# A change to a kernel

A Trainium2 kernel in raw Bass. Each change is traced through the code before it is run; then its result is given, and at the end why.

## The inputs

From the reference program:

~~~python
kernel_name = 'mk_flamingo_gated_d1_seqx_r4_3a1bd9'
~~~

The reference program's inputs, by name, type and shape:

~~~text
x: float32 [16, 256, 256]
ctx_1024: float32 [16, 77, 256]
g_xattn: float32 [1]
g_ffn: float32 [1]
L0_xattn_gamma_media: float32 [256]
L0_xattn_beta_media: float32 [256]
L0_xattn_gamma_lat: float32 [256]
L0_xattn_beta_lat: float32 [256]
L0_xattn_Wq: float32 [256, 1024]
L0_xattn_bq: float32 [1024]
L0_xattn_Wkv: float32 [256, 2048]
L0_xattn_bkv: float32 [2048]
L0_xattn_Wo: float32 [1024, 256]
L0_xattn_bo: float32 [256]
L0_ffn_router_weight: float32 [8, 256]
L0_ffn_correction_bias: float32 [8]
L0_ffn_w_gate: float32 [8, 256, 128]
L0_ffn_w_up: float32 [8, 256, 128]
L0_ffn_w_down: float32 [8, 128, 256]
L0_ffn_sw_gate: float32 [256, 128]
L0_ffn_sw_up: float32 [256, 128]
L0_ffn_sw_down: float32 [128, 256]
~~~

## The kernel

This version passes the check below. Parts that the changes do not touch are left out, as marked.

~~~python
from contextlib import ExitStack
import concourse.bass as bass
from concourse import mybir
F32 = mybir.dt.float32
F32R = mybir.dt.float32r
ALU = mybir.AluOpType
ACT = mybir.ActivationFunctionType
AX = mybir.AxisListType
P = 128
EPS = 1e-5
BATCH, TOK, DIM = 16, 256, 256
MEDIA = 77
HEADS, DH = 8, 128
INNER = HEADS * DH
KEYS = TOK + MEDIA
KPAD = KEYS + 1
FC = DIM // P
TT = TOK // P
STEPS = BATCH * HEADS
VGROUPS = 6
VG_AT = {7: 0, 0: 1, 1: 2, 2: 3, 3: 4, 4: 5}
SCALE = float(DH) ** -0.5
EXP, I = 8, 128
UNITS = 3
UN = (4, 4, 1)
UE = (0, 4, 8)
RAW = 3 * FC * INNER + HEADS * DIM
GU = 2 * (EXP + 1) * I + EXP
RAW_DMAS = 14
PAIRS = BATCH
def _wait(engine, sem, n):
    if not isinstance(n, int) or n > 0:
        engine.wait_ge(sem, n)
def _live(n, end):
    return not isinstance(n, int) or 0 <= n < end
def attention(nc, t, x_all, ident, raw, load_ffn):
    with ExitStack() as ctx:
        def sb(name, shape, dt=F32):
            return ctx.enter_context(nc.sbuf_tensor(name, shape, dt))
        def ps(name, shape):
            return ctx.enter_context(nc.psum_tensor(name, shape, F32))
        def sem(name):
            return ctx.enter_context(nc.semaphore(name))
        QO, KVO, OO = 0, FC * INNER, 3 * FC * INNER
        WN = OO + HEADS * DIM
# ... lines 46 to 53 left out
        def wq(w, c, h):
            return piece(w, 0)[:, c, h * DH:(h + 1) * DH]
        def wk(w, c, h):
            return piece(w, 1)[:, c, h * DH:(h + 1) * DH]
        def wv(w, c, half):
            return piece(w, 2)[:, c, half * 512:(half + 1) * 512]
        def wo(w, h):
            return piece(w, 3)[:, h, :]
        VR = 4 * FC + 3 * HEADS
# ... lines 63 to 102 left out
        vec_in, media_in = sem("vec_in"), sem("media_in")
# ... lines 104 to 120 left out
        def _(sp):
            x_tiles = t["x"].rearrange("b (i p) d -> p (b i) d", p=P)
            sp.dma_start(x_all[:, 0:TT, :], x_tiles[:, 0:TT, :]).then_inc(x_in[0], 16)
            sp.dma_start(ctx_in[:, :], t["ctx_1024"][0]).then_inc(media_in, 16)
            row = 0
            for name, rows in (("gamma_lat", FC), ("beta_lat", FC), ("gamma_media", FC), ("beta_media", FC),
                               ("bq", HEADS), ("bkv", 2 * HEADS)):
                sp.dma_start(vec_rows[row:row + rows, :],
                             t["L0_xattn_" + name].rearrange("(r p) -> r p", p=P)).then_inc(rows_in, 16)
                row += rows
            sp.dma_start(piece(raw, 0), t["L0_xattn_Wq"].rearrange("(c p) n -> p c n", p=P)).then_inc(w_in[0], 16)
            kv = t["L0_xattn_Wkv"].rearrange("(c p) n -> p c n", p=P)
            for n in (1, 2):
                sp.dma_start(piece(raw, n), kv[:, :, (n - 1) * INNER:n * INNER]).then_inc(w_in[n], 16)
            sp.dma_start(piece(raw, 3), t["L0_xattn_Wo"].rearrange("(c p) n -> p c n", p=P)).then_inc(w_in[3], 16)
            for n, (b0, b1) in enumerate(((1, 2), (2, BATCH))):
                sp.dma_start(x_all[:, TT * b0:TT * b1, :], x_tiles[:, TT * b0:TT * b1, :]).then_inc(x_in[n + 1], 16)
            sp.wait_ge(wlo_ready, 4)
            load_ffn(sp)
            with sp.Fori(1, BATCH) as b:
                sp.wait_ge(z_ready, 3 * b)
                sp.dma_start(ctx_in[:, :], t["ctx_1024"][bass.ds(b, 1)].rearrange("o j d -> (o j) d")).then_inc(media_in, 16)
        @block.gpsimd
        def _(pool):
            pool.memset(ident[:, :], 0.0).then_inc(id_ready, 1)
            pool.memset(mhalf[:, :], -0.5).then_inc(half_ready, 1)
            pool.memset(eps3[:, :], EPS).then_inc(half_ready, 1)
            pool.wait_ge(id_ready, 1)
            pool.affine_select(out=ident[:, :], in_=ident[:, :], compare_op=ALU.not_equal, fill=1.0, base=0,
                               pattern=[[-1, P]], channel_multiplier=1).then_inc(id_ready, 1)
            def reciprocal_deviations(b):
                ve, r1, sq, ve2, rr = (rs[:, n, :] for n in range(5))
                pool.wait_ge(stats_ready, 3 * (b + 1))
                _wait(pool, z_ready, 3 * b)
                pool.wait_ge(half_ready, 2)
                var = mv[:, :, 1]
                pool.tensor_tensor(ve, var, eps3[:, :], ALU.add).then_inc(rstd_step, 1)
                pool.wait_ge(rstd_step, 6 * b + 1)
                pool.tensor_tensor(r1, ve, mhalf[:, :], ALU.pow).then_inc(rstd_step, 1)
                pool.wait_ge(rstd_step, 6 * b + 2)
                pool.tensor_tensor(sq, r1, r1, ALU.mult).then_inc(rstd_step, 1)
                pool.wait_ge(rstd_step, 6 * b + 3)
                pool.tensor_tensor(sq, sq, var, ALU.mult).then_inc(rstd_step, 1)
                pool.wait_ge(rstd_step, 6 * b + 4)
                pool.tensor_tensor(ve2, sq, eps3[:, :], ALU.add).then_inc(rstd_step, 1)
                pool.wait_ge(rstd_step, 6 * b + 5)
                pool.tensor_tensor(sq, ve2, mhalf[:, :], ALU.pow).then_inc(rstd_step, 1)
                pool.wait_ge(rstd_step, 6 * b + 6)
                pool.tensor_tensor(rr, r1, sq, ALU.mult).then_inc(rstd_ready, 1)
            def step(b, h):
                s = HEADS * b + h
                pool.wait_ge(rinv_ready, s + 1)
                pool.tensor_tensor(prob[:, h % 2, 0, 0:KEYS], prob[:, h % 2, 0, 0:KEYS],
                                   rinv[:, h % 2, 0:1].to_broadcast([P, KEYS]), ALU.mult).then_inc(norm0_ready, 1)
                if h == 2 and _live(b + 1, BATCH):
                    reciprocal_deviations(b + 1)
                if h == 4:
                    rows = x_all[:, bass.ds(TT * b, TT), :]
                    pool.wait_ge(z_ready, 3 * (b + 1))
                    pool.wait_ge(tg_ready, 2)
                    pool.tensor_tensor(rows, rows, tgbo[:, :].unsqueeze(1).to_broadcast([P, TT, DIM]),
                                       ALU.add).then_inc(xb_ready, 1)
            reciprocal_deviations(0)
            for h in range(HEADS):
                step(0, h)
            with pool.Fori(1, BATCH - 1) as b:
                for h in range(HEADS):
                    step(b, h)
            for h in range(HEADS):
                step(BATCH - 1, h)
# ... lines 191 to 207 left out
            def tokens_hi(b):
                act.wait_ge(tok_scaled, 2 * FC * (b + 1))
                _wait(act, qk_projected, 2 * HEADS * b)
                _wait(act, v_projected, VGROUPS * b)
                act.activation(ln_hi[:, :, :], lnf[:, :, :], ACT.Copy).then_inc(lnhi_ready, 1)
            def k_part(u, par, h):
                act.wait_ge(qk_projected, 2 * u + 1)
                _wait(act, scored, 2 * (u - 1))
                act.activation(k_hi[:, par, :], ps_k[:, 0:KPAD], ACT.Identity,
                               bias=bkv[:, h:h + 1]).then_inc(khi_ready, 1)
            def q_part(u, par, h):
                act.wait_ge(qk_projected, 2 * u + 2)
                act.activation(q_hi[:, par, :], ps_qa[:, 0:TOK], ACT.Identity,
                               bias=bqs[:, h:h + 1]).then_inc(qhi_ready, 1)
# ... lines 222 to 291 left out
            def statistics(b):
                dve.wait_ge(x_in[min(b, 2) if isinstance(b, int) else 2], 16)
                for i in range(TT):
                    dve.bn_stats(stats[:, i, :], x_all[:, bass.ds(TT * b + i, 1), :].rearrange("p o d -> p (o d)"))\
                       .then_inc(bn_ready, 1)
                dve.wait_ge(media_in, 16 * (b + 1))
                dve.bn_stats(stats[0:MEDIA, 2, :], ctx_in[:, :]).then_inc(bn_ready, 1)
            def aggregate(b):
                for i in range(3):
                    rows = P if i < 2 else MEDIA
                    dve.bn_aggr(mv[0:rows, i, :], stats[0:rows, i, :]).then_inc(stats_ready, 1)
            def normalise(b):
                dve.wait_ge(rstd_ready, b + 1)
                _wait(dve, tok_turned, FC * b)
                for i in range(TT):
                    dve.tensor_scalar(z[:, i, :], x_all[:, bass.ds(TT * b + i, 1), :].rearrange("p o d -> p (o d)"),
                                      mv[:, i, 0:1], rs[:, 4, i:i + 1], ALU.subtract, ALU.mult).then_inc(z_ready, 1)
                dve.tensor_scalar(z[0:MEDIA, 2, :], ctx_in[:, :], mv[0:MEDIA, 2, 0:1], rs[0:MEDIA, 1, 2:3],
                                  ALU.subtract, ALU.mult).then_inc(z_ready, 1)
            def tokens_lo(b):
                dve.wait_ge(lnhi_ready, b + 1)
                dve.tensor_tensor(ln_lo[:, :, :], lnf[:, :, :], ln_hi[:, :, :].bitcast(F32),
                                  ALU.subtract).then_inc(lnlo_ready, 1)
# ... lines 315 to 421 left out
            def turn_tokens(b, c):
                pe.wait_ge(z_ready, 3 * (b + 1))
                if c == 0:
                    _wait(pe, vlo_ready, VGROUPS * b)
                else:
                    pe.wait_ge(tok_scaled, 2 * FC * b + 2)
                for i in range(TT):
                    pe.transpose(ps_v[:, i * P:(i + 1) * P], z[:, i, c * P:(c + 1) * P], ident[:, :])
                pe.transpose(ps_v[:, TOK:KEYS], z[0:MEDIA, 2, c * P:(c + 1) * P], ident[0:MEDIA, 0:MEDIA])\
                  .then_inc(tok_turned, 1)
# ... lines 432 to 523 left out
def ffn(nc, t, x_all, ident, raw_gu, raw_down, raw_in):
    with ExitStack() as ctx:
        def sb(name, shape, dt=F32):
            return ctx.enter_context(nc.sbuf_tensor(name, shape, dt))
        def ps(name, shape):
            return ctx.enter_context(nc.psum_tensor(name, shape, F32))
        def sem(name):
            return ctx.enter_context(nc.semaphore(name))
# ... lines 532 to 535 left out
        gf = sb("gf", [P, 1])
        tgf = sb("tgf", [P, 1])
        bias = sb("bias", [P, EXP])
        before = sb("before", [P, EXP, EXP])
        mhalf2 = sb("mhalf2", [P, TT])
        eps2 = sb("eps2", [P, TT])
        stats2 = sb("stats2", [P, TT, 6])
# ... lines 543 to 552 left out
        ft_lo = sb("ft_lo", [P, 2, 512], F32R)
        tl = sb("tl", [P, TT, EXP])
        comb = sb("comb", [P, TT, EXP + 1])
        sig = sb("sig", [P, TT, EXP])
        choice = sb("choice", [P, 2 * TT, 4])
        hl = sb("hl", [P, 2, 2 * TT, 2])
        top = sb("top", [P, 5, 2 * TT])
        pick = sb("pick", [P, 2 * TT])
        cmp_gt = sb("cmp_gt", [P, TT * EXP, EXP])
        cmp_eq = sb("cmp_eq", [P, TT * EXP, EXP])
        rank = sb("rank", [P, TT * EXP])
        wsum = sb("wsum", [P, 3, TT])
        y_out = sb("y_out", [P, 2, DIM])
        ps_g = [ps("ps_g0", [P, 512]), ps("ps_g1", [P, 512])]
        ps_u = [ps("ps_u0", [P, 512]), ps("ps_u1", [P, 512])]
        ps_sh = ps("ps_sh", [P, 512])
        ps_x = ps("ps_x", [P, 512])
        ps_f = ps("ps_f", [P, 512])
        ps_o = ps("ps_o", [P, 512])
        vec_in, ffn_gate, wsplit_hi, wsplit_lo = sem("f_vec_in"), sem("f_gate"), sem("f_wsplit_hi"), sem("f_wsplit_lo")
        masks, half2 = sem("f_masks"), sem("f_half")
        bn2, var_ready, rstep, rstd_ready, z_ready = sem("f_bn"), sem("f_var"), sem("f_rstep"), sem("f_rstd"), sem("f_z")
        x_turned, xthi_ready, xtlo_ready = sem("f_x_turned"), sem("f_xthi"), sem("f_xtlo")
        gu_done = sem("f_gu_done")
        tanh_done, a_done, h_done = sem("f_tanh"), sem("f_a"), sem("f_h")
        logit_tanh, comb_ready, route = sem("f_logit_tanh"), sem("f_comb"), sem("f_route")
        f_ready, f_turned, fthi_ready, ftlo_ready = sem("f_f"), sem("f_turned"), sem("f_fthi"), sem("f_ftlo")
        down_done, y_ready, y_stored = sem("f_down"), sem("f_y"), [sem("f_y_stored0"), sem("f_y_stored1")]
        SLOTS = ((0, 2), (0, 0), (1, 2), (0, 1), (1, 0), (1, 1))
        BANK = {(0, 0): 0, (0, 1): 1, (1, 0): 0, (1, 1): 1}
        DOWN = ((0, 0), (0, 1), (0, 2), (1, 0), (1, 1), (1, 2))
        NU = len(SLOTS)
        WEIGHTED = ((0, 2), (0, 0), (1, 2), (0, 1), (1, 0), (1, 1))
        W0 = 0
        GC = (0, 1024, 2048)
        ROUTE_STEPS = 21
        block = ctx.enter_context(nc.Block())
        @block.sync
        def _(sp):
            sp.dma_start(gf[:, :], t["g_ffn"].unsqueeze(0).to_broadcast([P, 1])).then_inc(vec_in, 16)
            sp.dma_start(bias[:, :], t["L0_ffn_correction_bias"].unsqueeze(0).to_broadcast([P, EXP])).then_inc(vec_in, 16)
            out = t["out"].rearrange("b (i p) d -> b i p d", p=P)
            def store(p):
                for i in range(TT):
                    sp.wait_ge(y_ready, TT * p + i + 1)
                    sp.dma_start(out[bass.ds(p, 1), i].rearrange("o p d -> (o p) d"), y_out[:, i, :]).then_inc(y_stored[i], 16)
            with sp.Fori(0, PAIRS) as p:
                store(p)
            for i in range(TT):
                sp.wait_ge(y_stored[i], 16 * PAIRS)
        @block.gpsimd
        def _(pool):
            pool.memset(mhalf2[:, :], -0.5).then_inc(half2, 1)
            pool.memset(eps2[:, :], EPS).then_inc(half2, 1)
            pool.memset(before[:, :, :], 1.0).then_inc(masks, 1)
            pool.memset(comb[:, :, EXP:EXP + 1], 0.5).then_inc(masks, 1)
            pool.wait_ge(masks, 2)
            pool.affine_select(out=before[:, :, :], in_=before[:, :, :], compare_op=ALU.is_gt, fill=0.0, base=0,
                               pattern=[[1, EXP], [-1, EXP]], channel_multiplier=0).then_inc(masks, 1)
            def reciprocal_deviation(p):
                pool.wait_ge(var_ready, TT * (p + 1))
                _wait(pool, z_ready, TT * p)
                pool.wait_ge(half2, 2)
                pool.tensor_tensor(rstd[:, 0, :], mv2[:, :, 1], eps2[:, :], ALU.add).then_inc(rstep, 1)
                pool.wait_ge(rstep, p + 1)
                pool.tensor_tensor(rstd[:, 1, :], rstd[:, 0, :], mhalf2[:, :], ALU.pow).then_inc(rstd_ready, 1)
            def pair(p, par):
                for n, (i, u) in enumerate(WEIGHTED):
                    pool.wait_ge(h_done, NU * p + n + 1)
                    if n == 0:
                        pool.wait_ge(comb_ready, p + 1)
                        pool.wait_ge(masks, 3)
                    _wait(pool, f_turned, NU * (p - 1) + DOWN.index((i, u)) + 1)
                    e0, ne = UE[u], UN[u]
                    pool.tensor_tensor(act_f[:, i, e0 * I:(e0 + ne) * I].rearrange("p (e i) -> p e i", e=ne),
                                       act_h[:, i, e0 * I:(e0 + ne) * I].rearrange("p (e i) -> p e i", e=ne),
                                       comb[:, i, e0:e0 + ne].unsqueeze(2).to_broadcast([P, ne, I]),
                                       ALU.mult).then_inc(f_ready, 1)
                    if n == 1 and _live(p + 1, PAIRS):
                        reciprocal_deviation(p + 1)
            reciprocal_deviation(0)
            pair(0, 0)
            pair(1, 1)
            with pool.Fori(2, PAIRS - 2, 2) as p:
                pair(p, 0)
                pair(p + 1, 1)
            pair(PAIRS - 2, 0)
            pair(PAIRS - 1, 1)
        def place(p, n):
            return NU * p + n
        @block.scalar
        def _(act):
            act.wait_ge(vec_in, 32)
            act.activation(tgf[:, :], gf[:, :], ACT.Tanh).then_inc(ffn_gate, 1)
            def tokens_hi(p, par):
                act.wait_ge(x_turned, p + 1)
                _wait(act, gu_done, NU * (p - 1))
                act.activation(xt_hi[:, par, :, :].rearrange("p c n -> p (c n)"), ps_x[:, :], ACT.Copy).then_inc(xthi_ready, 1)
            def down_hi(p, n):
                d = place(p, n)
                w = UN[DOWN[n][1]] * I
                act.wait_ge(f_turned, d + 1)
                _wait(act, down_done, d - 1)
                act.activation(ft_hi[:, n % 2, 0:w], ps_f[:, 0:w], ACT.Copy).then_inc(fthi_ready, 1)
            def pair(p, par):
                for n, (i, u) in enumerate(SLOTS):
                    w = UN[u] * I
                    act.wait_ge(gu_done, NU * p + n + 1)
                    _wait(act, a_done, NU * p + n - 1)
                    src = ps_sh if u == 2 else ps_g[BANK[i, u]]
                    act.activation(th[:, n % 2, 0:w], src[:, 0:w], ACT.Tanh, scale=0.5).then_inc(tanh_done, 1)
                    if u == 2:
                        _wait(act, comb_ready, p)
                        act.activation(tl[:, i, :], ps_sh[:, 2 * I:2 * I + EXP], ACT.Tanh, scale=0.5).then_inc(logit_tanh, 1)
                    if _live(p - 1, PAIRS):
                        down_hi(p - 1, n)
                    if n == 4 and _live(p + 1, PAIRS):
                        tokens_hi(p + 1, 1 - par)
            tokens_hi(0, 0)
            act.wait_ge(raw_in, 16 * RAW_DMAS)
            for c0, c1 in ((2048, GU), (0, 1024), (1024, 2048)):
                act.activation(gu_hi[:, :, c0:c1], raw_gu[:, :, c0:c1], ACT.Copy).then_inc(wsplit_hi, 1)
            act.activation(dn_hi[:, :, :], raw_down[:, :, :], ACT.Copy).then_inc(wsplit_hi, 1)
            pair(0, 0)
            pair(1, 1)
            with act.Fori(2, PAIRS - 2, 2) as p:
                pair(p, 0)
                pair(p + 1, 1)
            pair(PAIRS - 2, 0)
            pair(PAIRS - 1, 1)
            for n in range(NU):
                down_hi(PAIRS - 1, n)
        @block.vector
        def _(dve):
            def statistics(p):
                for i in range(TT):
                    dve.bn_stats(stats2[:, i, :], x_all[:, bass.ds(TT * p + i, 1), :].rearrange("p o d -> p (o d)"))\
                       .then_inc(bn2, 1)
            def aggregate(p):
                for i in range(TT):
                    dve.bn_aggr(mv2[:, i, :], stats2[:, i, :]).then_inc(var_ready, 1)
            def normalise(p):
                dve.wait_ge(rstd_ready, p + 1)
                _wait(dve, x_turned, p)
                for i in range(TT):
                    dve.tensor_scalar(z2[:, i, :], x_all[:, bass.ds(TT * p + i, 1), :].rearrange("p o d -> p (o d)"),
                                      mv2[:, i, 0:1], rstd[:, 1, i:i + 1], ALU.subtract, ALU.mult).then_inc(z_ready, 1)
            def tokens_lo(p, par):
                dve.wait_ge(xthi_ready, p + 1)
                dve.tensor_tensor(xt_lo[:, par, :, :].rearrange("p c n -> p (c n)"), ps_x[:, :],
                                  xt_hi[:, par, :, :].rearrange("p c n -> p (c n)").bitcast(F32),
                                  ALU.subtract).then_inc(xtlo_ready, 1)
            def down_lo(p, n):
                d = place(p, n)
                w = UN[DOWN[n][1]] * I
                dve.wait_ge(fthi_ready, d + 1)
                dve.tensor_tensor(ft_lo[:, n % 2, 0:w], ps_f[:, 0:w], ft_hi[:, n % 2, 0:w].bitcast(F32),
                                  ALU.subtract).then_inc(ftlo_ready, 1)
            def output(p, i):
                dve.wait_ge(down_done, place(p, 3 * i + 3))
                _wait(dve, y_stored[i], 16 * p)
                if isinstance(p, int) and p == 0:
                    dve.wait_ge(ffn_gate, 1)
                dve.scalar_tensor_tensor(out=y_out[:, i, :], in0=ps_o[:, 0:DIM], scalar=tgf[:, 0:1],
                                         in1=x_all[:, bass.ds(TT * p + i, 1), :].rearrange("p o d -> p (o d)"),
                                         op0=ALU.mult, op1=ALU.add).then_inc(y_ready, 1)
            def routing(p):
                dve.wait_ge(logit_tanh, TT * (p + 1))
                _wait(dve, f_ready, NU * p)
                if isinstance(p, int) and p == 0:
                    dve.wait_ge(masks, 3)
                    dve.wait_ge(vec_in, 32)
                done = 0
                def link(ins):
                    nonlocal done
                    done += 1
                    ins.then_inc(route, 1)
                    dve.wait_ge(route, ROUTE_STEPS * p + done)
                flat = choice[:, :, :].rearrange("p a b -> p (a b)")
                by_tile = flat.rearrange("p (i e) -> p i e", i=TT)
                link(dve.tensor_scalar(sig[:, :, :], tl[:, :, :], 0.5, 0.5, ALU.mult, ALU.add))
                link(dve.tensor_tensor(by_tile, sig[:, :, :], bias[:, :].unsqueeze(1).to_broadcast([P, TT, EXP]), ALU.add))
                link(dve.tensor_tensor(hl[:, 0], choice[:, :, 0:2], choice[:, :, 2:4], ALU.max))
                link(dve.tensor_tensor(hl[:, 1], choice[:, :, 0:2], choice[:, :, 2:4], ALU.min))
                link(dve.tensor_tensor(top[:, 0], hl[:, 0, :, 0], hl[:, 0, :, 1], ALU.max))
                link(dve.tensor_tensor(top[:, 1], hl[:, 0, :, 0], hl[:, 0, :, 1], ALU.min))
                link(dve.tensor_tensor(top[:, 2], hl[:, 1, :, 0], hl[:, 1, :, 1], ALU.max))
                link(dve.tensor_tensor(top[:, 3], top[:, 1], top[:, 2], ALU.max))
                link(dve.tensor_tensor(top[:, 4], top[:, 0], top[:, 3], ALU.add))
                sums = top[:, 4].rearrange("p (i g) -> p i g", g=2)
                picks = pick[:, :].rearrange("p (i g) -> p i g", g=2)
                link(dve.tensor_tensor(picks[:, :, 0], sums[:, :, 0], sums[:, :, 1], ALU.is_ge))
                link(dve.tensor_tensor(picks[:, :, 1], sums[:, :, 1], sums[:, :, 0], ALU.is_gt))
                link(dve.tensor_tensor(choice[:, :, :], choice[:, :, :], pick[:, :].unsqueeze(2).to_broadcast([P, 2 * TT, 4]), ALU.mult))
                other = by_tile.unsqueeze(2).to_broadcast([P, TT, EXP, EXP])
                own = by_tile.unsqueeze(3).to_broadcast([P, TT, EXP, EXP])
                gt4 = cmp_gt[:, :, :].rearrange("p (i e) f -> p i e f", i=TT)
                eq4 = cmp_eq[:, :, :].rearrange("p (i e) f -> p i e f", i=TT)
                link(dve.tensor_tensor(gt4, other, own, ALU.is_gt))
                link(dve.tensor_tensor(eq4, other, own, ALU.is_equal))
                link(dve.tensor_tensor(eq4, eq4, before[:, :, :].unsqueeze(1).to_broadcast([P, TT, EXP, EXP]), ALU.mult))
                link(dve.tensor_tensor(cmp_gt[:, :, :], cmp_gt[:, :, :], cmp_eq[:, :, :], ALU.add))
                link(dve.tensor_reduce(rank[:, :], cmp_gt[:, :, :], AX.X, ALU.add))
                link(dve.scalar_tensor_tensor(out=sig[:, :, :], in0=rank[:, :].rearrange("p (i e) -> p i e", i=TT), scalar=2.0,
                                              in1=sig[:, :, :], op0=ALU.is_lt, op1=ALU.mult))
                link(dve.tensor_reduce(wsum[:, 0, :], sig[:, :, :], AX.X, ALU.add))
                link(dve.tensor_scalar(wsum[:, 1, :], wsum[:, 0, :], 1e-20, None, ALU.add))
                link(dve.reciprocal(wsum[:, 2, :], wsum[:, 1, :]))
                assert done == ROUTE_STEPS
                dve.scalar_tensor_tensor(out=comb[:, :, 0:EXP], in0=sig[:, :, :], scalar=0.5,
                                         in1=wsum[:, 2, :].unsqueeze(2).to_broadcast([P, TT, EXP]),
                                         op0=ALU.mult, op1=ALU.mult).then_inc(comb_ready, 1)
            def pair(p, par):
                for n, (i, u) in enumerate(SLOTS):
                    w, e0 = UN[u] * I, UE[u]
                    if n == 1 and _live(p + 1, PAIRS):
                        dve.wait_ge(bn2, TT * (p + 2))
                        dve.wait_ge(rstd_ready, p + 1)
                    g_bank = ps_sh[:, 0:w] if u == 2 else ps_g[BANK[i, u]][:, 0:w]
                    u_bank = ps_sh[:, w:2 * w] if u == 2 else ps_u[BANK[i, u]][:, 0:w]
                    dve.wait_ge(tanh_done, NU * p + n + 1)
                    if u == 2:
                        dve.wait_ge(logit_tanh, TT * p + i + 1)
                    _wait(dve, h_done, NU * p + n - 1)
                    dve.scalar_tensor_tensor(out=act_a[:, n % 2, 0:w], in0=th[:, n % 2, 0:w], scalar=1.0, in1=g_bank,
                                             op0=ALU.add, op1=ALU.mult).then_inc(a_done, 1)
                    if n == 1 and _live(p + 1, PAIRS):
                        aggregate(p + 1)
                    dve.wait_ge(a_done, NU * p + n + 1)
                    _wait(dve, f_ready, NU * (p - 1) + n + 1)
                    dve.tensor_tensor(act_h[:, i, e0 * I:e0 * I + w], act_a[:, n % 2, 0:w], u_bank,
                                      ALU.mult).then_inc(h_done, 1)
                    if _live(p - 1, PAIRS):
                        down_lo(p - 1, n)
                        if n == 3:
                            output(p - 1, 0)
                    if n == 0:
                        if _live(p - 2, PAIRS):
                            output(p - 2, 1)
                        if _live(p + 1, PAIRS):
                            statistics(p + 1)
                    if n == 2:
                        routing(p)
                        if _live(p + 1, PAIRS):
                            normalise(p + 1)
                    if n == 4 and _live(p + 1, PAIRS):
                        tokens_lo(p + 1, 1 - par)
            statistics(0)
            dve.wait_ge(bn2, TT)
            aggregate(0)
            normalise(0)
            tokens_lo(0, 0)
            for n, (c0, c1) in enumerate(((2048, GU), (0, 1024), (1024, 2048))):
                dve.wait_ge(wsplit_hi, n + 1)
                dve.tensor_tensor(gu_lo[:, :, c0:c1], raw_gu[:, :, c0:c1], gu_hi[:, :, c0:c1].bitcast(F32),
                                  ALU.subtract).then_inc(wsplit_lo, 1)
            dve.wait_ge(wsplit_hi, 4)
            dve.tensor_tensor(dn_lo[:, :, :], raw_down[:, :, :], dn_hi[:, :, :].bitcast(F32),
                              ALU.subtract).then_inc(wsplit_lo, 1)
            pair(0, 0)
            pair(1, 1)
            with dve.Fori(2, PAIRS - 2, 2) as p:
                pair(p, 0)
                pair(p + 1, 1)
            pair(PAIRS - 2, 0)
            pair(PAIRS - 1, 1)
            output(PAIRS - 2, 1)
            for n in range(NU):
                down_lo(PAIRS - 1, n)
                if n == 3:
                    output(PAIRS - 1, 0)
            output(PAIRS - 1, 1)
        @block.tensor
        def _(pe):
            def turn_tokens(p):
                pe.wait_ge(z_ready, TT * (p + 1))
                _wait(pe, xtlo_ready, p)
                for c in range(FC):
                    for i in range(TT):
                        mm = pe.transpose(ps_x[:, c * TOK + i * P:c * TOK + (i + 1) * P], z2[:, i, c * P:(c + 1) * P], ident[:, :])
                mm.then_inc(x_turned, 1)
            def gate_up(p, par, n):
                i, u = SLOTS[n]
                tok = slice(i * P, (i + 1) * P)
                last = {0: NU * (p - 1) + 3, 1: NU * (p - 1) + 5, 2: NU * p + 1, 3: NU * (p - 1) + 6,
                        4: NU * p + 2, 5: NU * p + 4}[n]
                _wait(pe, h_done, last)
                if n == 0:
                    pe.wait_ge(xtlo_ready, p + 1)
                w = 2 * I + EXP if u == 2 else 512
                banks = [(ps_sh, GC[2])] if u == 2 else [(ps_g[BANK[i, u]], GC[u]), (ps_u[BANK[i, u]], GC[u] + 512)]
                for bank, c0 in banks:
                    k = 0
                    for c in range(FC):
                        for a, m in ((xt_hi, gu_hi), (xt_hi, gu_lo), (xt_lo, gu_hi)):
                            mm = pe.matmul(bank[:, 0:w], a[:, par, c, tok], m[:, c, c0:c0 + w], start=k == 0, stop=k == 5)
                            k += 1
                mm.then_inc(gu_done, 1)
            def turn_f(p, n):
                i, u = DOWN[n]
                d = place(p, n)
                pe.wait_ge(f_ready, NU * p + WEIGHTED.index((i, u)) + 1)
                _wait(pe, ftlo_ready, d)
                for k in range(UN[u]):
                    e = UE[u] + k
                    mm = pe.transpose(ps_f[:, k * P:(k + 1) * P], act_f[:, i, e * I:(e + 1) * I], ident[:, :])
                mm.then_inc(f_turned, 1)
            def down(p, n):
                i, u = DOWN[n]
                pe.wait_ge(ftlo_ready, place(p, n) + 1)
                if u == 0:
                    _wait(pe, y_ready, TT * p + i)
                for k in range(UN[u]):
                    e = UE[u] + k
                    for m, (a, wd) in enumerate(((ft_hi, dn_hi), (ft_hi, dn_lo), (ft_lo, dn_hi))):
                        mm = pe.matmul(ps_o[:, 0:DIM], a[:, n % 2, k * P:(k + 1) * P], wd[:, e, :],
                                       start=u == 0 and k == 0 and m == 0, stop=u == 2 and m == 2)
                mm.then_inc(down_done, 1)
            def pair(p, par):
                for n in range(NU):
                    if isinstance(p, int) and p == 0 and n in (0, 1, 3):
                        pe.wait_ge(wsplit_lo, {0: 1, 1: 2, 3: 3}[n])
                    gate_up(p, par, n)
                    if n == 0:
                        if _live(p - 2, PAIRS):
                            down(p - 2, NU - 1)
                    elif _live(p - 1, PAIRS):
                        if isinstance(p, int) and p == 1 and n == 1:
                            pe.wait_ge(wsplit_lo, 4)
                        down(p - 1, n - 1)
                    if n == 4 and _live(p + 1, PAIRS):
                        turn_tokens(p + 1)
                    if _live(p - 1, PAIRS):
                        turn_f(p - 1, n)
            turn_tokens(0)
            pair(0, 0)
            pair(1, 1)
            with pe.Fori(2, PAIRS - 2, 2) as p:
                pair(p, 0)
                pair(p + 1, 1)
            pair(PAIRS - 2, 0)
            pair(PAIRS - 1, 1)
            down(PAIRS - 2, NU - 1)
            for n in range(NU):
                if n:
                    down(PAIRS - 1, n - 1)
                turn_f(PAIRS - 1, n)
            down(PAIRS - 1, NU - 1)
def load_ffn_weights(engine, t, raw_gu, raw_down, raw_in):
    for c in range(FC):
        rows = slice(c * P, (c + 1) * P)
        for half in range(2):
            for k, name in enumerate(("w_gate", "w_up")):
                engine.dma_start(raw_gu[:, c, half * 1024 + k * 512:half * 1024 + (k + 1) * 512].rearrange("p (e i) -> p e i", e=4),
                                 t["L0_ffn_" + name][half * 4:half * 4 + 4, rows, :].rearrange("e p i -> p e i")).then_inc(raw_in, 16)
    for k, name in enumerate(("sw_gate", "sw_up")):
        engine.dma_start(raw_gu[:, :, 2048 + k * I:2048 + (k + 1) * I],
                         t["L0_ffn_" + name].rearrange("(c p) i -> p c i", p=P)).then_inc(raw_in, 16)
    engine.dma_start(raw_down[:, 0:EXP, :], t["L0_ffn_w_down"].rearrange("e p d -> p e d")).then_inc(raw_in, 16)
    engine.dma_start(raw_down[:, EXP, :], t["L0_ffn_sw_down"]).then_inc(raw_in, 16)
    for c in range(FC):
        engine.dma_start(raw_gu[:, c, 2048 + 2 * I:GU],
                         t["L0_ffn_router_weight"][:, c * P:(c + 1) * P].rearrange("e p -> p e"),
                         allow_slow_non_contiguous=True).then_inc(raw_in, 16)
def build(nc, t):
    with ExitStack() as ctx:
        x_all = ctx.enter_context(nc.sbuf_tensor("x_all", [P, TT * BATCH, DIM], F32))
        ident = ctx.enter_context(nc.sbuf_tensor("ident", [P, P], F32))
        raw = ctx.enter_context(nc.sbuf_tensor("raw", [P, RAW], F32))
        raw_in = ctx.enter_context(nc.semaphore("raw_in"))
# ... lines 923 to 926 left out
_INS = ['x', 'ctx_1024', 'g_xattn', 'g_ffn', 'L0_xattn_gamma_media', 'L0_xattn_beta_media', 'L0_xattn_gamma_lat',
# ... lines 928 to 930 left out
def kernel(**inputs):
# ... lines 932 to 937 left out
    for name in _INS:
        a = _np.ascontiguousarray(inputs[name])
        arrays[f"in_{name}_dram"] = a
        t[name] = nc.dram_tensor(f"in_{name}_dram", a.shape, _mybir.dt.from_np(a.dtype), kind="ExternalInput").ap()
    t["out"] = nc.dram_tensor("out_0_dram", (BATCH, TOK, DIM), F32, kind="ExternalOutput").ap()
# ... lines 943 to 946 left out
~~~

## The check

Each version is built for the chip and then run in the instruction-level simulator with its race detector on. The run must end, and the outputs must be finite and agree with the reference within bounds. A version can fail by a data race, a semaphore race, a deadlock, NaN or inf, wrong values, a read of memory that it has not written, or a refusal by the build. The simulator fills memory that was never written with NaN and refuses most reads of bytes that still belong to an earlier tile.

## Change 1, to the kernel above

~~~diff
--- before.py
+++ after.py
@@ -536,6 +536,7 @@
         gf = sb("gf", [P, 1])
         tgf = sb("tgf", [P, 1])
         bias = sb("bias", [P, EXP])
+        bias_half = sb("bias_half", [P, EXP])
         before = sb("before", [P, EXP, EXP])
         mhalf2 = sb("mhalf2", [P, TT])
         eps2 = sb("eps2", [P, TT])
@@ -553,15 +554,14 @@
         ft_lo = sb("ft_lo", [P, 2, 512], F32R)
         tl = sb("tl", [P, TT, EXP])
         comb = sb("comb", [P, TT, EXP + 1])
-        sig = sb("sig", [P, TT, EXP])
+        sig = sb("sig", [P, TT, EXP + 1])
         choice = sb("choice", [P, 2 * TT, 4])
-        hl = sb("hl", [P, 2, 2 * TT, 2])
-        top = sb("top", [P, 5, 2 * TT])
+        sums6 = sb("sums6", [P, 2 * TT, 6])
+        gsum = sb("gsum", [P, 2 * TT])
         pick = sb("pick", [P, 2 * TT])
-        cmp_gt = sb("cmp_gt", [P, TT * EXP, EXP])
-        cmp_eq = sb("cmp_eq", [P, TT * EXP, EXP])
+        cmp_both = sb("cmp_both", [P, TT * EXP, 2 * EXP])
         rank = sb("rank", [P, TT * EXP])
-        wsum = sb("wsum", [P, 3, TT])
+        wsum = sb("wsum", [P, 2, TT])
         y_out = sb("y_out", [P, 2, DIM])
         ps_g = [ps("ps_g0", [P, 512]), ps("ps_g1", [P, 512])]
         ps_u = [ps("ps_u0", [P, 512]), ps("ps_u1", [P, 512])]
@@ -570,7 +570,7 @@
         ps_f = ps("ps_f", [P, 512])
         ps_o = ps("ps_o", [P, 512])
         vec_in, ffn_gate, wsplit_hi, wsplit_lo = sem("f_vec_in"), sem("f_gate"), sem("f_wsplit_hi"), sem("f_wsplit_lo")
-        masks, half2 = sem("f_masks"), sem("f_half")
+        masks, half2, consts = sem("f_masks"), sem("f_half"), sem("f_consts")
         bn2, var_ready, rstep, rstd_ready, z_ready = sem("f_bn"), sem("f_var"), sem("f_rstep"), sem("f_rstd"), sem("f_z")
         x_turned, xthi_ready, xtlo_ready = sem("f_x_turned"), sem("f_xthi"), sem("f_xtlo")
         gu_done = sem("f_gu_done")
@@ -582,10 +582,9 @@
         BANK = {(0, 0): 0, (0, 1): 1, (1, 0): 0, (1, 1): 1}
         DOWN = ((0, 0), (0, 1), (0, 2), (1, 0), (1, 1), (1, 2))
         NU = len(SLOTS)
-        WEIGHTED = ((0, 2), (0, 0), (1, 2), (0, 1), (1, 0), (1, 1))
-        W0 = 0
         GC = (0, 1024, 2048)
-        ROUTE_STEPS = 21
+        ROUTE_STEPS = 16
+        DOWN_LAG, DOWN_AT, OUT_LAG = NU + 2, NU + 3, NU + 4
         block = ctx.enter_context(nc.Block())
         @block.sync
         def _(sp):
@@ -617,7 +616,9 @@
                 pool.wait_ge(rstep, p + 1)
                 pool.tensor_tensor(rstd[:, 1, :], rstd[:, 0, :], mhalf2[:, :], ALU.pow).then_inc(rstd_ready, 1)
             def pair(p, par):
-                for n, (i, u) in enumerate(WEIGHTED):
+                if _live(p + 1, PAIRS):
+                    reciprocal_deviation(p + 1)
+                for n, (i, u) in enumerate(SLOTS):
                     pool.wait_ge(h_done, NU * p + n + 1)
                     if n == 0:
                         pool.wait_ge(comb_ready, p + 1)
@@ -628,8 +629,6 @@
                                        act_h[:, i, e0 * I:(e0 + ne) * I].rearrange("p (e i) -> p e i", e=ne),
                                        comb[:, i, e0:e0 + ne].unsqueeze(2).to_broadcast([P, ne, I]),
                                        ALU.mult).then_inc(f_ready, 1)
-                    if n == 1 and _live(p + 1, PAIRS):
-                        reciprocal_deviation(p + 1)
             reciprocal_deviation(0)
             pair(0, 0)
             pair(1, 1)
@@ -638,6 +637,8 @@
                 pair(p + 1, 1)
             pair(PAIRS - 2, 0)
             pair(PAIRS - 1, 1)
+        def lagged(p, n, lag):
+            return p + (n - lag) // NU, (n - lag) % NU
         def place(p, n):
             return NU * p + n
         @block.scalar
@@ -664,14 +665,16 @@
                     if u == 2:
                         _wait(act, comb_ready, p)
                         act.activation(tl[:, i, :], ps_sh[:, 2 * I:2 * I + EXP], ACT.Tanh, scale=0.5).then_inc(logit_tanh, 1)
-                    if _live(p - 1, PAIRS):
-                        down_hi(p - 1, n)
-                    if n == 4 and _live(p + 1, PAIRS):
+                    q, m = lagged(p, n, DOWN_LAG)
+                    if _live(q, PAIRS):
+                        down_hi(q, m)
+                    if n == 5 and _live(p + 1, PAIRS):
                         tokens_hi(p + 1, 1 - par)
-            tokens_hi(0, 0)
             act.wait_ge(raw_in, 16 * RAW_DMAS)
             for c0, c1 in ((2048, GU), (0, 1024), (1024, 2048)):
                 act.activation(gu_hi[:, :, c0:c1], raw_gu[:, :, c0:c1], ACT.Copy).then_inc(wsplit_hi, 1)
+                if c0 == 0:
+                    tokens_hi(0, 0)
             act.activation(dn_hi[:, :, :], raw_down[:, :, :], ACT.Copy).then_inc(wsplit_hi, 1)
             pair(0, 0)
             pair(1, 1)
@@ -680,8 +683,9 @@
                 pair(p + 1, 1)
             pair(PAIRS - 2, 0)
             pair(PAIRS - 1, 1)
-            for n in range(NU):
-                down_hi(PAIRS - 1, n)
+            for n in range(DOWN_LAG):
+                q, m = lagged(PAIRS, n, DOWN_LAG)
+                down_hi(q, m)
         @block.vector
         def _(dve):
             def statistics(p):
@@ -716,55 +720,73 @@
                 dve.scalar_tensor_tensor(out=y_out[:, i, :], in0=ps_o[:, 0:DIM], scalar=tgf[:, 0:1],
                                          in1=x_all[:, bass.ds(TT * p + i, 1), :].rearrange("p o d -> p (o d)"),
                                          op0=ALU.mult, op1=ALU.add).then_inc(y_ready, 1)
-            def routing(p):
+            flat = choice[:, :, :].rearrange("p a b -> p (a b)")
+            by_tile = flat.rearrange("p (i e) -> p i e", i=TT)
+            scores = sig[:, :, 0:EXP]
+            both = cmp_both[:, :, :].rearrange("p (i e) n -> p i e n", i=TT)
+            def choices(p):
                 dve.wait_ge(logit_tanh, TT * (p + 1))
-                _wait(dve, f_ready, NU * p)
-                if isinstance(p, int) and p == 0:
-                    dve.wait_ge(masks, 3)
-                    dve.wait_ge(vec_in, 32)
-                done = 0
-                def link(ins):
-                    nonlocal done
-                    done += 1
-                    ins.then_inc(route, 1)
-                    dve.wait_ge(route, ROUTE_STEPS * p + done)
-                flat = choice[:, :, :].rearrange("p a b -> p (a b)")
-                by_tile = flat.rearrange("p (i e) -> p i e", i=TT)
-                link(dve.tensor_scalar(sig[:, :, :], tl[:, :, :], 0.5, 0.5, ALU.mult, ALU.add))
-                link(dve.tensor_tensor(by_tile, sig[:, :, :], bias[:, :].unsqueeze(1).to_broadcast([P, TT, EXP]), ALU.add))
-                link(dve.tensor_tensor(hl[:, 0], choice[:, :, 0:2], choice[:, :, 2:4], ALU.max))
-                link(dve.tensor_tensor(hl[:, 1], choice[:, :, 0:2], choice[:, :, 2:4], ALU.min))
-                link(dve.tensor_tensor(top[:, 0], hl[:, 0, :, 0], hl[:, 0, :, 1], ALU.max))
-                link(dve.tensor_tensor(top[:, 1], hl[:, 0, :, 0], hl[:, 0, :, 1], ALU.min))
-                link(dve.tensor_tensor(top[:, 2], hl[:, 1, :, 0], hl[:, 1, :, 1], ALU.max))
-                link(dve.tensor_tensor(top[:, 3], top[:, 1], top[:, 2], ALU.max))
-                link(dve.tensor_tensor(top[:, 4], top[:, 0], top[:, 3], ALU.add))
-                sums = top[:, 4].rearrange("p (i g) -> p i g", g=2)
+                _wait(dve, comb_ready, p)
+                dve.scalar_tensor_tensor(out=by_tile, in0=tl[:, :, :], scalar=0.5,
+                                         in1=bias_half[:, :].unsqueeze(1).to_broadcast([P, TT, EXP]),
+                                         op0=ALU.mult, op1=ALU.add).then_inc(route, 1)
+                dve.tensor_scalar(scores, tl[:, :, :], 0.5, 0.5, ALU.mult, ALU.add).then_inc(route, 1)
+            def pair_sums(p):
+                dve.wait_ge(route, ROUTE_STEPS * p + 2)
+                dve.tensor_tensor(sums6[:, :, 0:3], choice[:, :, 0:3], choice[:, :, 1:4], ALU.add).then_inc(route, 1)
+                dve.tensor_tensor(sums6[:, :, 3:5], choice[:, :, 0:2], choice[:, :, 2:4], ALU.add).then_inc(route, 1)
+                dve.tensor_tensor(sums6[:, :, 5:6], choice[:, :, 0:1], choice[:, :, 3:4], ALU.add).then_inc(route, 1)
+            def group_sums(p):
+                dve.wait_ge(route, ROUTE_STEPS * p + 5)
+                dve.tensor_reduce(gsum[:, :], sums6[:, :, :], AX.X, ALU.max).then_inc(route, 1)
+            def pick_group(p):
+                dve.wait_ge(route, ROUTE_STEPS * p + 6)
+                g = gsum[:, :].rearrange("p (i g) -> p i g", g=2)
                 picks = pick[:, :].rearrange("p (i g) -> p i g", g=2)
-                link(dve.tensor_tensor(picks[:, :, 0], sums[:, :, 0], sums[:, :, 1], ALU.is_ge))
-                link(dve.tensor_tensor(picks[:, :, 1], sums[:, :, 1], sums[:, :, 0], ALU.is_gt))
-                link(dve.tensor_tensor(choice[:, :, :], choice[:, :, :], pick[:, :].unsqueeze(2).to_broadcast([P, 2 * TT, 4]), ALU.mult))
+                dve.tensor_tensor(picks[:, :, 0], g[:, :, 0], g[:, :, 1], ALU.is_ge).then_inc(route, 1)
+                dve.tensor_tensor(picks[:, :, 1], g[:, :, 1], g[:, :, 0], ALU.is_gt).then_inc(route, 1)
+            def mask_choices(p):
+                dve.wait_ge(route, ROUTE_STEPS * p + 8)
+                dve.tensor_tensor(choice[:, :, :], choice[:, :, :], pick[:, :].unsqueeze(2).to_broadcast([P, 2 * TT, 4]),
+                                  ALU.mult).then_inc(route, 1)
+            def compare(p):
+                dve.wait_ge(route, ROUTE_STEPS * p + 9)
                 other = by_tile.unsqueeze(2).to_broadcast([P, TT, EXP, EXP])
                 own = by_tile.unsqueeze(3).to_broadcast([P, TT, EXP, EXP])
-                gt4 = cmp_gt[:, :, :].rearrange("p (i e) f -> p i e f", i=TT)
-                eq4 = cmp_eq[:, :, :].rearrange("p (i e) f -> p i e f", i=TT)
-                link(dve.tensor_tensor(gt4, other, own, ALU.is_gt))
-                link(dve.tensor_tensor(eq4, other, own, ALU.is_equal))
-                link(dve.tensor_tensor(eq4, eq4, before[:, :, :].unsqueeze(1).to_broadcast([P, TT, EXP, EXP]), ALU.mult))
-                link(dve.tensor_tensor(cmp_gt[:, :, :], cmp_gt[:, :, :], cmp_eq[:, :, :], ALU.add))
-                link(dve.tensor_reduce(rank[:, :], cmp_gt[:, :, :], AX.X, ALU.add))
-                link(dve.scalar_tensor_tensor(out=sig[:, :, :], in0=rank[:, :].rearrange("p (i e) -> p i e", i=TT), scalar=2.0,
-                                              in1=sig[:, :, :], op0=ALU.is_lt, op1=ALU.mult))
-                link(dve.tensor_reduce(wsum[:, 0, :], sig[:, :, :], AX.X, ALU.add))
-                link(dve.tensor_scalar(wsum[:, 1, :], wsum[:, 0, :], 1e-20, None, ALU.add))
-                link(dve.reciprocal(wsum[:, 2, :], wsum[:, 1, :]))
-                assert done == ROUTE_STEPS
-                dve.scalar_tensor_tensor(out=comb[:, :, 0:EXP], in0=sig[:, :, :], scalar=0.5,
-                                         in1=wsum[:, 2, :].unsqueeze(2).to_broadcast([P, TT, EXP]),
+                dve.tensor_tensor(both[:, :, :, 0:EXP], other, own, ALU.is_gt).then_inc(route, 1)
+                dve.tensor_tensor(both[:, :, :, EXP:], other, own, ALU.is_equal).then_inc(route, 1)
+            def break_ties(p):
+                dve.wait_ge(route, ROUTE_STEPS * p + 11)
+                dve.tensor_tensor(both[:, :, :, EXP:], both[:, :, :, EXP:],
+                                  before[:, :, :].unsqueeze(1).to_broadcast([P, TT, EXP, EXP]), ALU.mult).then_inc(route, 1)
+            def ranks(p):
+                dve.wait_ge(route, ROUTE_STEPS * p + 12)
+                dve.tensor_reduce(rank[:, :], cmp_both[:, :, :], AX.X, ALU.add).then_inc(route, 1)
+            def select_scores(p):
+                dve.wait_ge(route, ROUTE_STEPS * p + 13)
+                dve.scalar_tensor_tensor(out=scores, in0=rank[:, :].rearrange("p (i e) -> p i e", i=TT), scalar=2.0,
+                                         in1=scores, op0=ALU.is_lt, op1=ALU.mult).then_inc(route, 1)
+            def score_sum(p):
+                dve.wait_ge(route, ROUTE_STEPS * p + 14)
+                dve.tensor_reduce(wsum[:, 0, :], sig[:, :, :], AX.X, ALU.add).then_inc(route, 1)
+            def invert_sum(p):
+                dve.wait_ge(route, ROUTE_STEPS * p + 15)
+                dve.reciprocal(wsum[:, 1, :], wsum[:, 0, :]).then_inc(route, 1)
+            def weights(p):
+                dve.wait_ge(route, ROUTE_STEPS * p + 16)
+                _wait(dve, f_ready, NU * p)
+                dve.scalar_tensor_tensor(out=comb[:, :, 0:EXP], in0=scores, scalar=0.5,
+                                         in1=wsum[:, 1, :].unsqueeze(2).to_broadcast([P, TT, EXP]),
                                          op0=ALU.mult, op1=ALU.mult).then_inc(comb_ready, 1)
+            ROUTING = {2: ((), (choices,), (pair_sums,)),
+                       3: ((group_sums,), (pick_group,), (mask_choices,)),
+                       4: ((compare,), (break_ties, ranks), (select_scores, score_sum, invert_sum, weights))}
             def pair(p, par):
                 for n, (i, u) in enumerate(SLOTS):
                     w, e0 = UN[u] * I, UE[u]
+                    q, m = lagged(p, n, OUT_LAG)
+                    if m % 3 == 2 and _live(q, PAIRS):
+                        output(q, m // 3)
                     if n == 1 and _live(p + 1, PAIRS):
                         dve.wait_ge(bn2, TT * (p + 2))
                         dve.wait_ge(rstd_ready, p + 1)
@@ -772,43 +794,50 @@
                     u_bank = ps_sh[:, w:2 * w] if u == 2 else ps_u[BANK[i, u]][:, 0:w]
                     dve.wait_ge(tanh_done, NU * p + n + 1)
                     if u == 2:
-                        dve.wait_ge(logit_tanh, TT * p + i + 1)
+                        dve.wait_ge(logit_tanh, TT * p + (n > 0) + 1)
                     _wait(dve, h_done, NU * p + n - 1)
                     dve.scalar_tensor_tensor(out=act_a[:, n % 2, 0:w], in0=th[:, n % 2, 0:w], scalar=1.0, in1=g_bank,
                                              op0=ALU.add, op1=ALU.mult).then_inc(a_done, 1)
                     if n == 1 and _live(p + 1, PAIRS):
                         aggregate(p + 1)
+                    for routing in ROUTING.get(n, ((),) * 3)[0]:
+                        routing(p)
                     dve.wait_ge(a_done, NU * p + n + 1)
                     _wait(dve, f_ready, NU * (p - 1) + n + 1)
                     dve.tensor_tensor(act_h[:, i, e0 * I:e0 * I + w], act_a[:, n % 2, 0:w], u_bank,
                                       ALU.mult).then_inc(h_done, 1)
-                    if _live(p - 1, PAIRS):
-                        down_lo(p - 1, n)
-                        if n == 3:
-                            output(p - 1, 0)
-                    if n == 0:
-                        if _live(p - 2, PAIRS):
-                            output(p - 2, 1)
-                        if _live(p + 1, PAIRS):
-                            statistics(p + 1)
-                    if n == 2:
+                    for routing in ROUTING.get(n, ((),) * 3)[1]:
                         routing(p)
-                        if _live(p + 1, PAIRS):
-                            normalise(p + 1)
-                    if n == 4 and _live(p + 1, PAIRS):
+                    q, m = lagged(p, n, DOWN_LAG)
+                    if _live(q, PAIRS):
+                        down_lo(q, m)
+                    for routing in ROUTING.get(n, ((),) * 3)[2]:
+                        routing(p)
+                    if n == 0 and _live(p + 1, PAIRS):
+                        statistics(p + 1)
+                    if n == 3 and _live(p + 1, PAIRS):
+                        normalise(p + 1)
+                    if n == 5 and _live(p + 1, PAIRS):
                         tokens_lo(p + 1, 1 - par)
             statistics(0)
             dve.wait_ge(bn2, TT)
             aggregate(0)
-            normalise(0)
-            tokens_lo(0, 0)
+            dve.wait_ge(vec_in, 32)
+            dve.tensor_scalar(bias_half[:, :], bias[:, :], 0.5, None, ALU.add).then_inc(consts, 1)
+            dve.memset(sig[:, :, EXP:EXP + 1], 1e-20).then_inc(consts, 1)
             for n, (c0, c1) in enumerate(((2048, GU), (0, 1024), (1024, 2048))):
                 dve.wait_ge(wsplit_hi, n + 1)
                 dve.tensor_tensor(gu_lo[:, :, c0:c1], raw_gu[:, :, c0:c1], gu_hi[:, :, c0:c1].bitcast(F32),
                                   ALU.subtract).then_inc(wsplit_lo, 1)
+                if n == 0:
+                    normalise(0)
+                if n == 1:
+                    tokens_lo(0, 0)
             dve.wait_ge(wsplit_hi, 4)
             dve.tensor_tensor(dn_lo[:, :, :], raw_down[:, :, :], dn_hi[:, :, :].bitcast(F32),
                               ALU.subtract).then_inc(wsplit_lo, 1)
+            dve.wait_ge(consts, 2)
+            dve.wait_ge(masks, 3)
             pair(0, 0)
             pair(1, 1)
             with dve.Fori(2, PAIRS - 2, 2) as p:
@@ -816,12 +845,13 @@
                 pair(p + 1, 1)
             pair(PAIRS - 2, 0)
             pair(PAIRS - 1, 1)
-            output(PAIRS - 2, 1)
-            for n in range(NU):
-                down_lo(PAIRS - 1, n)
-                if n == 3:
-                    output(PAIRS - 1, 0)
-            output(PAIRS - 1, 1)
+            for n in range(OUT_LAG):
+                q, m = lagged(PAIRS, n, OUT_LAG)
+                if m % 3 == 2:
+                    output(q, m // 3)
+                q, m = lagged(PAIRS, n, DOWN_LAG)
+                if q < PAIRS:
+                    down_lo(q, m)
         @block.tensor
         def _(pe):
             def turn_tokens(p):
@@ -851,7 +881,7 @@
             def turn_f(p, n):
                 i, u = DOWN[n]
                 d = place(p, n)
-                pe.wait_ge(f_ready, NU * p + WEIGHTED.index((i, u)) + 1)
+                pe.wait_ge(f_ready, NU * p + SLOTS.index((i, u)) + 1)
                 _wait(pe, ftlo_ready, d)
                 for k in range(UN[u]):
                     e = UE[u] + k
@@ -873,17 +903,16 @@
                     if isinstance(p, int) and p == 0 and n in (0, 1, 3):
                         pe.wait_ge(wsplit_lo, {0: 1, 1: 2, 3: 3}[n])
                     gate_up(p, par, n)
-                    if n == 0:
-                        if _live(p - 2, PAIRS):
-                            down(p - 2, NU - 1)
-                    elif _live(p - 1, PAIRS):
-                        if isinstance(p, int) and p == 1 and n == 1:
+                    q, m = lagged(p, n, DOWN_AT)
+                    if _live(q, PAIRS):
+                        if isinstance(q, int) and q == 0 and m == 0:
                             pe.wait_ge(wsplit_lo, 4)
-                        down(p - 1, n - 1)
+                        down(q, m)
                     if n == 4 and _live(p + 1, PAIRS):
                         turn_tokens(p + 1)
-                    if _live(p - 1, PAIRS):
-                        turn_f(p - 1, n)
+                    q, m = lagged(p, n, DOWN_LAG)
+                    if _live(q, PAIRS):
+                        turn_f(q, m)
             turn_tokens(0)
             pair(0, 0)
             pair(1, 1)
@@ -892,12 +921,12 @@
                 pair(p + 1, 1)
             pair(PAIRS - 2, 0)
             pair(PAIRS - 1, 1)
-            down(PAIRS - 2, NU - 1)
-            for n in range(NU):
-                if n:
-                    down(PAIRS - 1, n - 1)
-                turn_f(PAIRS - 1, n)
-            down(PAIRS - 1, NU - 1)
+            for n in range(DOWN_AT):
+                q, m = lagged(PAIRS, n, DOWN_AT)
+                down(q, m)
+                q, m = lagged(PAIRS, n, DOWN_LAG)
+                if q < PAIRS:
+                    turn_f(q, m)
 def load_ffn_weights(engine, t, raw_gu, raw_down, raw_in):
     for c in range(FC):
         rows = slice(c * P, (c + 1) * P)
~~~

### Trace

1. Hunks in order.
- Buffers: `bias_half` is new; `sig` grows to EXP+1 columns; `hl`, `top`, `cmp_gt`, `cmp_eq` are replaced by `sums6`, `gsum`, `cmp_both`; `wsum` has 2 rows. Semaphore `consts` is new.
- Constants: `WEIGHTED`, `W0` go; ROUTE_STEPS = 16; lags are 8, 9, 10.
- Pool: `reciprocal_deviation(p+1)` moves to the head of `pair`, and the order becomes SLOTS.
- `lagged` is new.
- Scalar: `down_hi` lag 8, `tokens_hi` at n=5, `tokens_hi(0,0)` after the second weight split, new tail.
- Vector: routing is cut into 12 functions; `output` lag 10, `down_lo` lag 8, `normalise` at n=3, `tokens_lo` at n=5; prologue and tail change.
- Tensor: `down` lag 9, `turn_f` lag 8, new tail.

2. Names and space. `WEIGHTED` was the same tuple as SLOTS, so `SLOTS.index` gives the same f_ready counts. Per-partition bytes: +32 (bias_half), +8 (sig), +96, +16, against -64, -80, -8; `cmp_both` equals the old two (1024). Net about 0. `lagged` is defined before the scalar block, its first user.

3. Prologue. Is there a cycle? Vector: aggregate(0), constants, then wsplit_hi ≥ 1, gu_lo part 0, normalise(0). Scalar splits (2048,GU) and (0,1024) with no wait on tokens, then tokens_hi(0,0) waits x_turned ≥ 1, which needs z_ready 2 from normalise(0). Vector then waits wsplit_hi 2 and in tokens_lo xthi_ready 1. Tensor needs xtlo_ready 1 and wsplit_lo 1. Every arrow points backwards. rstd_ready 1 comes from `reciprocal_deviation(0)`, needing var_ready 2.

4. Constants. `bias_half` reads `bias` after `vec_in, 32`, the total of both DMAs. Before pair(0,0) come `consts, 2` and `masks, 3`, so `bias_half`, `sig[..., 8]` and `before` are complete. The removed `vec_in`/`masks` waits of routing are thereby replaced.

5. Route counts: choices 2, pair_sums 5, group_sums 6, pick 8, mask 9, compare 11, break_ties 12, ranks 13, select 14, score_sum 15, invert 16. Each function waits for exactly the total before it, and weights waits for 16. ROUTING runs n=2: choices after h, pair_sums after down_lo; n=3: three; n=4: the rest. The order of counts is kept.

6. Values. The six sums are (01),(12),(23),(02),(13),(03): all pairs of four, and their maximum is top1+top2. Rank is the sum over 16 columns, gt plus eq·before, as before. The score sum includes 1e-20 as a ninth column. `choice` = 0.5·tl + (bias+0.5) differs from the old in the last rounding only; a flip needs a near-exact tie. The patterns have at most three free dims, as `other` already had; SBUF operands all start at partition 0.

7. Reuse in routing. `choices(p)` writes `choice` and `sig` after comb_ready ≥ p, whose producer waited for route 16p, so all readers of the former trip are done. `tl` is rewritten by Scalar after comb_ready ≥ p, and weights follows both reads of `tl`. `comb` is rewritten after f_ready ≥ 6p, so Pool's reads of pair p-1 have ended. In slots u=2, `(n > 0)` gives 1 and 2, equal to i+1 for SLOTS 0 and 2; the Vector read of ps_sh stays behind the Scalar read.

8. Lag arithmetic. Lag 8: n=0,1 give (p-2, 4..5), n=2..5 give (p-1, 0..3). Lag 9: n=0..2 give (p-2, 3..5), n=3..5 give (p-1, 0..2). Lag 10: outputs at n=0 (p-2, i=0) and n=3 (p-2, i=1). Pair 1: turn_f(0,0..3), down(0,0..2) with wsplit_lo 4 at n=3, where q is the integer 0. Loop p=2: down(0,3..5), outputs of 0. Tails: Scalar n=0..7 covers (14,4),(14,5),(15,0..5); Tensor down covers (14,3..5),(15,0..5), turn_f skips n=8; Vector outputs at n=0,3,6,9. Nothing is missed or repeated.

9. Is the gate wait lost? `output` waits `ffn_gate` only for `isinstance(p, int) and p == 0`. output(0,0) was in pair(1) with an integer; now it comes from the Fori body at p=2, symbolic, so that wait is never emitted. The read of `tgf` must be ordered otherwise. `tgf` is Scalar's first activation; Vector has since waited tanh_done 12 and more from later activations. The Trainium skill says the ScalarE queue is strict FIFO and that engine-attached increments fire on completion; the counted waits `wsplit_hi, n+1` in this code already need those increments in completion order. So tanh_done at 12 follows completion of `tgf`. This is closed by the tanh_done wait, though by inference about completion order.

10. ps_o. down(q,3) at n=0 waits y_ready 2q+1, output(q,0) at the head of Vector's same slot. That output waits down_done 6q+3, issued one Tensor slot before. down(q+1,0) at n=3 waits y_ready 2q+2, output(q,1) at slot n=3. No write meets a read.

11. Deadlock through Pool. Pool pair p first needs var_ready 2(p+2) from Vector slot 6p+1 and z_ready 2(p+1). Vector slots 6p and 6p+1 need f_ready 6(p-1)+1 and +2, from Pool's previous pair. Vector slot 6p+2 needs f(p-1,2), which needs f_turned of (p-2,5): Tensor slot 6p+1, which needs ftlo from slot 6p. weights(p) at slot 6p+4 needs f(p-1,5), which needs f_turned (p-2,4), slot 6p. normalise(p+1) at 6p+3 needs rstd_ready p+2, from Pool's head of pair p. turn_tokens(p+1) at Tensor n=4 needs that normalise; no Vector work up to n=3 waits on Tensor slot n=4. All go backwards; the last pair drains through step 8's tails.

12. Token and down buffers. normalise(p+1) rewrites `z2` after x_turned p+1. tokens_hi(p+1) waits gu_done 6p, freeing that parity of `xt_hi`; `xt_lo` follows through xthi_ready. ps_x: turn_tokens waits xtlo_ready p. `ft_hi` waits down_done d-1, `ps_f` waits ftlo_ready d, `act_f` waits f_turned. `mv2`: aggregate(p+1) waits rstd_ready p+1, so Pool's read is over; normalise(p)'s reads ended before x_turned, then xthi, which tokens_lo(p) awaited. `stats2` is rewritten after aggregate(p), whose var_ready Pool awaited before the rstd_ready that normalise awaited.

13. Weighing. No fault is certain. The riskiest new access is `scalar=tgf[:, 0:1]` in the symbolic output, closed by `dve.wait_ge(tanh_done, NU * p + n + 1)` with Scalar's in-order completion. Second is near-tie rounding in `choice`. The forecast is a pass.

Verdict before the run: it passes the check (chance of passing: 86 in 100).

### Result

The version passed the check.

## Why change 1 passed

A near version deadlocked:

~~~text
DeadlockException: Deadlock detected!
simulate(): machine quiescent with 31 timeline(s) still parked — deadlock:
  core 0 I-3226: parked on SemWait { wait: SyncWait { sync_type: semaphore, id: 173, ant_name: Some("f_turned"), wait_mode: sem_ge_imm, wait_value: Some(6), wait_reg: None }, receive_overhead_ns: 35 }
  core 0 I-3487: parked on SemWait { wait: SyncWait { sync_type: semaphore, id: 173, ant_name: Some("f_turned"), wait_mode: sem_ge_reg, wait_value: None, wait_reg: Some("Activation_tmp_3483") }, receive_overhead_ns: 4 }
[cut]
~~~

From that version to this one:

~~~diff
--- before.py
+++ after.py
@@ -785,4 +785,7 @@
                 for n, (i, u) in enumerate(SLOTS):
                     w, e0 = UN[u] * I, UE[u]
+                    q, m = lagged(p, n, OUT_LAG)
+                    if m % 3 == 2 and _live(q, PAIRS):
+                        output(q, m // 3)
                     if n == 1 and _live(p + 1, PAIRS):
                         dve.wait_ge(bn2, TT * (p + 2))
@@ -811,7 +814,4 @@
                     for routing in ROUTING.get(n, ((),) * 3)[2]:
                         routing(p)
-                    q, m = lagged(p, n, OUT_LAG)
-                    if m % 3 == 2 and _live(q, PAIRS):
-                        output(q, m // 3)
                     if n == 0 and _live(p + 1, PAIRS):
                         statistics(p + 1)
@@ -847,10 +847,10 @@
             pair(PAIRS - 1, 1)
             for n in range(OUT_LAG):
+                q, m = lagged(PAIRS, n, OUT_LAG)
+                if m % 3 == 2:
+                    output(q, m // 3)
                 q, m = lagged(PAIRS, n, DOWN_LAG)
                 if q < PAIRS:
                     down_lo(q, m)
-                q, m = lagged(PAIRS, n, OUT_LAG)
-                if m % 3 == 2:
-                    output(q, m // 3)
         @block.tensor
         def _(pe):
~~~

The tightest place is the order of `output` against `down_lo` in one Vector slot.

At n=0 Tensor runs `down(p-2, 3)`, then `turn_f(p-2, 4)`. With u=0, `down` meets `_wait(pe, y_ready, TT * p + i)` before its matmuls, the increment of `output(p-2, 0)`. Vector's `down_lo(p-2, 4)` needs `fthi_ready`, hence `f_turned` from that `turn_f`. So `output` must precede `down_lo`. The hoisted `output(q, m // 3)` does, and all it needs from Tensor is `down_done` from `down(p-2, 2)`, one slot earlier.

The near version places `output` after `down_lo`: `down` waits for `output`, `output` stands behind `down_lo`, and `down_lo` waits for the `turn_f` behind `down`. This closes at p=2, n=0, where `f_turned` stays at 4. The message fits: the register wait is likely Scalar's `down_hi(0, 4)`, needing 5; the immediate wait for 6 is likely Pool in pair 1 at slot (1, 2). n=3 has the same shape with `down(p-1, 0)` and `down_lo(p-1, 1)`, and the tail repeats it (both not reached).

The deciding rule, each engine taking its waits in program order, comes from the code and agrees with the message.

On a chip. No chip run of this version is shown, and a pass in the simulator leaves that open.

The trace in hindsight. The forecast was right. One clause is too broad: step 5 says that each function waits for exactly the route total before it, but `choices` has no `route` wait and is ordered by `_wait(dve, comb_ready, p)`, as step 7 says. Step 10 decided it: it placed `output(q,0)` "at the head of Vector's same slot" and found its `down_done` 6q+3 one Tensor slot earlier; both recount correctly. It did not say why the head matters: `turn_f` stands behind `down` on Tensor, and `down_lo` needs it. Step 11's walk also leaves out the `y_ready` wait, and step 13 ranked the `tgf` read as riskiest instead. The pass settles, for the simulator only, the `tgf` read of step 9 and the near-tie rounding of step 6. No step leaned on left-out lines; step 9 rested on inference about completion order.

To carry over. When a software pipeline's lags change, check within each slot that a step releasing a buffer on one engine comes before any step on that engine that waits for work queued behind the buffer's next writer.
